# A change to a kernel

A Trainium2 kernel in raw Bass. Each change is traced through the code before it is run; then its result is given, and at the end why.

## The inputs

From the reference program:

~~~python
kernel_name = 'mk_adaln_d1_jaxref_r8_e8f9ed'
~~~

The reference program's inputs, by name, type and shape:

~~~text
L0_attn_x: float32 [8, 256, 128]
L0_attn_W_qkv: float32 [384, 128]
L0_attn_W_o: float32 [128, 128]
L0_ffn_W1: float32 [128, 512]
L0_ffn_b1: float32 [512]
L0_ffn_W2: float32 [512, 128]
L0_ffn_b2: float32 [128]
L0_ffn_ln_gamma: float32 [128]
L0_ffn_ln_beta: float32 [128]
L0_ffn_Wr: float32 [128, 8]
L0_ffn_br: float32 [8]
L0_c: float32 [8, 128]
L0_wmod: float32 [128, 768]
~~~

## The kernel

This version passes the check below. Parts that the changes do not touch are left out, as marked.

~~~python
from contextlib import ExitStack
import math
import numpy as np
import concourse.bass as bass
from concourse import mybir
F32 = mybir.dt.float32
BF16 = mybir.dt.bfloat16
U32 = mybir.dt.uint32
ALU = mybir.AluOpType
ACT = mybir.ActivationFunctionType
AX = mybir.AxisListType
P = 128
B, S, D = 8, 256, 128
NH, HD = 16, 8
NBLK = S // P
FF = 512
NC = FF // P
NE = 8
G = 4
HG = NH // G
NPART = 3
R_PROD = NPART * NPART * HD
R_BIAS = 6
R_MAX = 2
R_S = R_PROD + R_BIAS
R_E = R_S + R_MAX
E_LAG = 6
T_FIRST = -10
AT_N1, AT_T, AT_QK, AT_SPLIT, AT_V = -10, -8, -7, -6, -5
AT_NMT = G
OWN_SPLIT = 2
AT_OT, AT_Y = E_LAG + G + 1, E_LAG + G + 2
NBITS = 31
NEG = -1.0e30
EPS = 1e-5
ROTS = 4
# ... lines 37 to 51 stand in the diff
L_STEP = 34
F1_ORDER = (0, 2, 1, 3, 4, 5, 6, 7)
F1_LATE = F1_ORDER[2:]
F1_STEPS = {36: (0,), 37: (1,), 38: (2, 3)}
NF = 4
assert len(SLOT) == NBITS and SLOT[-1] < W1_STEP
NPAIR = B // 2
POOL_SETS = 18
def alone(n):
    return 0 <= SLOT[n] < E_LAG or (SLOT[n] >= E_LAG and (SLOT[n] % G == 2 or SLOT[n] % G == 3 and SLOT[n] < H_STEP[0]))
def adaln_block(nc, x, w_qkv, w_o, w1, b1, w2, b2, gamma, beta, wr, br, c, wmod,
                k_const, q_const, ident_c, probe_c, parts_dram, rows_dram, out):
    with ExitStack() as ctx:
        def sb(name, shape, dt=F32):
            return ctx.enter_context(nc.sbuf_tensor(name, shape, dt))
        def sem(name):
            return ctx.enter_context(nc.semaphore(name))
# ... lines 69 to 71 left out
        ones_b = sb("ones_b", [P, P], BF16)
# ... lines 73 to 78 left out
        w2_sb = sb("w2_sb", [P, NC, D])
        w1p = sb("w1p", [P, FF])
        w2p = sb("w2p", [P, NC, D])
# ... lines 82 to 87 left out
        vecs = sb("vecs", [NC + 3, P])
        cols = sb("cols", [P, NC + 3])
        colsa = sb("colsa", [P, NC + 3])
        b1p = sb("b1p", [P, NC])
# ... lines 92 to 109 left out
        Qs = sb("Qs", [P, ROTS, NH, S], BF16)
# ... lines 111 to 114 left out
        nmT = sb("nmT", [2 * NH, 2, S], BF16)
# ... lines 116 to 144 left out
        hid = sb("hid", [P, 2, NC, 4 * P])
# ... lines 146 to 149 left out
        rmask = hid.rearrange("p a c t -> p (a c t)").bitcast(BF16).rearrange("p (m k c t) -> p m k c t", m=2, k=2, c=NC)[:, 1]
        rtmp = sb("rtmp", [P, NC])
        yt_flat = yt.rearrange("p a i d -> p (a i d)")
        ahead = [t[:, 0].rearrange("p h t -> p (h t)").bitcast(F32).rearrange("p (c t) -> p c t", c=NC) for t in (Qs, Ks)]
# ... lines 154 to 161 left out
        banks = [ctx.enter_context(nc.psum_tensor(f"bank{i}", [P, 512], F32)) for i in range(8)]
        psS, psE, psO, psU, psQ, psX = banks[0:2], banks[2:4], banks[4], banks[5], banks[6], banks[7]
        x_in = [sem(f"x_in{b}") for b in range(B)]
        names = ["qkvw_in", "c_in", "ident_in", "wmod_in", "vec_in", "w1_in", "w2_in", "bc_in", "probe_in", "mask_set",
                 "pool_set", "dve_set", "act_set", "pe_set",
                 "ln_stat", "ln_rstd", "neg_mean", "n1_done", "t_done", "h1_done", "qk_done", "v_done", "v_out",
                 "hi_done", "res_done", "mid_done", "split_done", "s_done", "max_done", "nmT_done", "nm_split", "nmr_done", "nm_self",
# ... lines 169 to 173 left out
                 "f1_done", "raw_act", "raw_dve", "f2_done", "gelu_done", "y_read", "ob_done", "pert_done", "b1p_done",
                 "b1abs_done", "b1m_done", "b1rank", "b2m_done", "b2rank", "b2p_done", "dve_self", "pool_self", "act_self"]
# ... lines 176 to 180 left out
        group_in = [sem(f"group_in{i}") for i in range(G)]
        stored = [sem(f"stored{i}") for i in range(2)]
        mrow_in = [sem(f"mrow_in{i}") for i in range(2)]
# ... lines 184 to 186 left out
        ROT = lambda b: b % ROTS
        def batch_at(t, offset):
            k = t - offset
            return k // G if k % G == 0 and 0 <= k // G < B else None
        def lagged(t, lag):
            k = t - lag
            return (k // G, k % G, k) if 0 <= k < B * G else (None, None, None)
# ... lines 194 to 197 left out
        def signs_through(n):
            return sum(3 if alone(k) else 2 for k in range(n + 1))
        SETS = {}
        count = 0
        for name, k in (("sil1", 1), ("sil2", 1), ("silu", 1), ("wq", 1), ("wk", 1), ("wv", 1), ("wo", 1), ("sa", 1),
                        ("modT", 1), ("absg", 1), ("maxg", 1), ("sgn", 1), ("sgn2", 1), ("gates", 1), ("cb", 1),
                        ("rows", 1), ("cols", 1), ("wrg", 1), ("beta", 1), ("gs", 1), ("all", 1)):
# ... lines 205 to 207 left out
        def _(sp):
            def fixed_rows(r):
                sp.dma_start(Qs[R_PROD:R_S, r].rearrange("r h t -> r (h t)"), q_const).then_inc(const_in[r], 16)
                sp.dma_start(Ks[R_PROD:R_E, r].rearrange("r h t -> r (h t)"), k_const).then_inc(const_in[r], 16)
            sp.dma_start(c_in[:, :], c).then_inc(q["c_in"], 16)
            sp.dma_start(x_all[:, 0], x[0].rearrange("(i p) d -> p i d", p=P)).then_inc(x_in[0], 16)
            sp.dma_start(wmod_sb[:, :], wmod).then_inc(q["wmod_in"], 16)
            fixed_rows(0)
            sp.dma_start(x_all[:, 1], x[1].rearrange("(i p) d -> p i d", p=P)).then_inc(x_in[1], 16)
            sp.dma_start(vecs[0:NC, :], b1.rearrange("(c p) -> c p", p=P)).then_inc(q["vec_in"], 16)
            for r, vec in enumerate((b2, gamma, beta)):
                sp.dma_start(vecs[NC + r:NC + r + 1, :], vec.rearrange("(a n) -> a n", a=1)).then_inc(q["vec_in"], 16)
            sp.dma_start(probe.rearrange("p n c -> p (n c)"), probe_c.partition_broadcast(P)).then_inc(q["probe_in"], 16)
            sp.dma_start(wr_sb[:, :], wr).then_inc(q["vec_in"], 16)
            sp.dma_start(br_bc[:, :], br.partition_broadcast(P)).then_inc(q["vec_in"], 16)
            sp.dma_start(w1_sb[:, :], w1).then_inc(q["w1_in"], 16)
            sp.dma_start(w2_sb[:, :, :], w2.rearrange("(c p) d -> p c d", p=P)).then_inc(q["w2_in"], 16)
            sp.dma_start(x_all[:, 2], x[2].rearrange("(i p) d -> p i d", p=P)).then_inc(x_in[2], 16)
            def bias_rows():
                sp.dma_start(b1_bc[:, :], b1.partition_broadcast(P)).then_inc(q["bc_in"], 16)
                sp.dma_start(b2_bc[:, :], b2.partition_broadcast(P)).then_inc(q["bc_in"], 16)
            def block_in(k):
                sp.dma_start(x_all[:, k], x[k].rearrange("(i p) d -> p i d", p=P)).then_inc(x_in[k], 16)
            def rows_to_dram():
                sp.wait_ge(q["dve_set"], SETS["rows"])
                sp.dma_start(rows_dram, rows[:, :, :]).then_inc(q["rows_out"], 16)
            def gate_rows():
                sp.wait_ge(q["rows_out"], 16)
                sp.dma_start(rows_bc[:, :, 0, :], rows_dram[:, 0, :].partition_broadcast(P)).then_inc(q["gate_in"], 16)
            def other_rows(i):
                bs = slice(i * B // ROW_DMAS, (i + 1) * B // ROW_DMAS)
                for b in range(bs.start, bs.stop):
                    sp.dma_start(rows_bc[:, b, 1:4, :], rows_dram[b, 1:4, :].partition_broadcast(P)).then_inc(rows_in[i], 16)
            def write_parts(b):
                i = b % 2
                sp.wait_ge(q["split_done"], b + 1)
                sp.dma_start(parts_dram[b, 0:6].rearrange("s p t -> p s t"), part8[:, i]).then_inc(part_w[i], 16)
                sp.dma_start(parts_dram[b, 6:8].rearrange("s p t -> p s t"), part8[:, i, 3:5]).then_inc(part_w[i], 16)
            def stack(b):
                i = b % 2
                if b >= ROTS:
                    sp.wait_ge(q["e_done"], 3 * G * (b - ROTS + 1))
                sp.wait_ge(part_w[i], 32 * (b // 2 + 1))
                for g in range(G if b == 0 else 1):
                    hs = slice(HG * g, HG * (g + 1)) if b == 0 else slice(0, NH)
                    for stack_t, first, turn in ((Qs, 0, 0), (Ks, NPART, P * S)):
                        part = parts_dram[b, first:first + NPART].rearrange("s (d h) t -> (s d) (h t)", d=HD)
                        three = bass.AP(tensor=part.tensor, offset=part.offset + hs.start * S,
# ... lines 256 to 261 stand in the diff
            write_parts(1)
            fixed_rows(1)
            block_in(3)
            stack(1)
            block_in(4)
            gate_rows()
# ... lines 268 to 287 stand in the diff
            for k in range(2):
                sp.wait_ge(q["ob_done"], NPAIR + k)
                sp.dma_start(out[B - 2 + k].rearrange("(i t) d -> t i d", t=P),
                             ob[:, (NPAIR - 1) % 2, NBLK * k:NBLK * (k + 1)]).then_inc(stored[(NPAIR - 1) % 2], 16)
            sp.wait_ge(stored[0], 16 * 2)
            sp.wait_ge(stored[1], 16 * 3)
        @block.gpsimd
        def _(gp):
            gp.memset(ones_b[:, :], 1.0).then_inc(q["pool_set"], 1)
            gp.memset(ones_f[:, :], 1.0).then_inc(q["pool_set"], 1)
            gp.memset(mask5[:, 0:HG, :], 0.0).then_inc(q["pool_set"], 1)
            gp.memset(mhalf[:, :], -0.5).then_inc(q["pool_set"], 1)
            for i in range(4):
                gp.memset(Vx[:, i], 1.0).then_inc(q["pool_set"], 1)
            gp.memset(beta_w[:, :], 1.0).then_inc(q["pool_set"], 1)
            low, high = K_STAT - 1, P * FF - K_STAT
            signed = lambda k: 2 * k - P * FF
# ... lines 305 to 345 left out
            def second_rstd(b):
                deviation("ln2_stat", (b,), ve1, mv1, rs1, "ln2_rstd")
            def second_normal(b):
                gp.wait_ge(q["ln2_rstd"], b + 1)
                if b >= 2:
                    gp.wait_ge(q["h2_done"], b - 1)
                for i in range(NBLK):
                    k = NBLK * b + i
                    last = gp.tensor_scalar(n2[:, NBLK * (b % 2) + i, :], x_all[:, b, i, :], mv1[:, k, 0:1], rs1[:, k:k + 1],
                                            op0=ALU.subtract, op1=ALU.mult)
                last.then_inc(q["n2_done"], 1)
# ... lines 357 to 369 left out
            def bias_masks(i):
                gp.wait_ge(q["b1abs_done"], 1)
                gp.tensor_scalar(rmask[:, i % 2, i // 2], b1a[:, :], colsa[:, i // 2:i // 2 + 1], None,
                                 op0=(ALU.is_gt, ALU.is_lt)[i % 2]).then_inc(q["b1m_done"], 1)
            for t in range(T_FIRST, T_END):
                b, g, e = lagged(t, E_LAG)
                if b is not None:
                    for j in range(3):
                        gp.wait_ge(q["exp_done"], 3 * e + j + 1)
                        if j == 0:
                            v = PT[:, e % 2, 0].rearrange("p (h q) -> p h q", h=HG)
                        else:
                            v = PT[:, e % 2, j].rearrange("p (h q) -> p h q", h=2)[:, :, 0:P]
                        gp.affine_select(out=v, in_=v, compare_op=ALU.is_ge, fill=0.0, base=0,
                                         pattern=[[0, v.shape[1]], [1, P]], channel_multiplier=-1).then_inc(q["sel_done"], 1)
                if t - 1 in LN1_AT:
                    b = LN1_AT[t - 1]
                    rstd(NBLK * b, NBLK * (b + 1), b + 1)
                b = batch_at(t, AT_N1)
                if b:
                    normal(b)
                b = batch_at(t, AT_SPLIT)
                if b is not None and b >= OWN_SPLIT:
                    lower_parts(b)
                if 0 <= t - WO_STEP < B:
# ... lines 395 to 410 stand in the diff
                    router_ln(p)
                c_exp(p)
        @block.scalar
        def _(act):
            act.dma_start(ident[:, :], ident_c).then_inc(q["ident_in"], 16)
            act.dma_start(wqkv_in[:, :, :], w_qkv.rearrange("(j p) d -> p j d", p=P)).then_inc(q["qkvw_in"], 16)
            act.dma_start(wo_in[:, :], w_o).then_inc(q["qkvw_in"], 16)
            act.wait_ge(q["pe_set"], 1)
            act.activation(c_e[:, :], psQ[:, 0:B], ACT.Exp, scale=-1.0).then_inc(q["act_set"], 1)
            def magnitudes():
                act.wait_ge(q["w1_in"], 16)
# ... lines 422 to 430 stand in the diff
                    return
                u = 3 * e + j
                act.wait_ge(q["e_done"], u + 1)
                if e >= 2 and j == 0:
                    act.wait_ge(q["pv_done"], e - 1)
                act.activation(PT[:, e % 2, j], psE[u % 2][:, :], ACT.Exp).then_inc(q["exp_done"], 1)
            def sign_count(n, col, w):
                act.wait_ge(q["cand_done"], n + 1)
                if n:
                    act.wait_ge(q["tot_done"], n)
                act.activation(msk[:, col], w[:, :], ACT.Sign, bias=cand[:, col:col + 1].bitcast(F32),
                               scale=-(1.0 - 2.0 ** -24), accum_out=acc[:, col:col + 1]).then_inc(q["m_act"], 1)
            def c_act_h(p):
                act.wait_ge(q["h2T_psum"], p + 1)
                if p >= 2:
                    act.wait_ge(q["f1_done"], 4 * (F1_ORDER.index(2 * p - 3) + 1))
                    act.wait_ge(q["lgT_done"], p - 1)
                act.activation(h2T[:, p % 2], (psE[1] if p >= 2 else psQ)[:, :], ACT.Copy).then_inc(q["h2T_done"], 1)
            def c_act_l(p):
# ... lines 450 to 452 left out
                act.activation(lgT[:, :], (psE[1] if p else psX)[0:NE, :], ACT.Copy).then_inc(q["lgT_out"], 1)
            def gelus(n):
                p, w = n // 2, n % 2
                for ch in range(NC):
                    if n == 0 and ch == 0:
                        act.wait_ge(q["raw_act"], NC)
                    elif n == 2 and ch == 0:
                        act.wait_ge(q["raw_dve"], NC)
                    elif n in F1_LATE:
                        act.wait_ge(q["f1_done"], 4 * F1_ORDER.index(n) + ch + 1)
                    if ch == 0 and n in F1_LATE[2:]:
                        act.wait_ge(q["f2_done"], F1_LATE[F1_LATE.index(n) - 2] + 1)
                    if n == 1 and ch == 0:
                        act.wait_ge(q["b1p_done"], 1)
                    bias = b1p[:, ch:ch + 1] if w else cols[:, ch:ch + 1]
                    source = psF[ch][:, :] if n in F1_LATE else hid_of(n)[:, ch, :]
                    act.activation(hid_of(n)[:, ch, :], source, ACT.Gelu_apprx_tanh, bias=bias).then_inc(q["gelu_done"], 1)
            for t in range(T_FIRST, T_END):
                n = sel_bit(t)
                b = batch_at(t - 1, AT_OT)
                if b is not None:
# ... lines 474 to 476 left out
                    act.activation(AT[:, :], psX[:, 0:S], ACT.Copy).then_inc(q["at_out"], 1)
                if n is not None:
                    sign_count(n, 2, w1a)
                if n is not None:
                    sign_count(n, 3, w2a)
                    if alone(n):
                        sign_count(n, 1, w2a)
                b = batch_at(t - 1, AT_T)
                if b is not None:
# ... lines 486 to 492 left out
                b = batch_at(t - 1, AT_QK)
                if b is not None:
# ... lines 495 to 501 left out
                b = batch_at(t - 1, AT_V)
                if b is not None:
# ... lines 504 to 506 left out
                    if b >= 4:
                        act.wait_ge(q["pv_done"], G * (b - 3))
# ... lines 509 to 513 left out
                n, ch = AHEAD.get(t - 1, (None, None))
                if n == 0:
                    act.wait_ge(q["f1_done"], ch + 1)
                    act.activation(hid_of(0)[:, ch, :], psQ[:, :], ACT.Copy).then_inc(q["raw_act"], 1)
                if t == L_STEP + 1:
                    c_act_l(0)
                exp_unit(t, 0)
                if t >= B * G:
                    exp_unit(t, 1)
                b = batch_at(t, AT_NMT)
                if b is not None:
                    act.wait_ge(q["nmT_done"], b + 1)
                    if b >= 2:
                        act.wait_ge(mrow_in[b % 2], 16 * (b // 2))
                    act.activation(nmT[:, b % 2, :], psO[0:2 * NH, 0:S], ACT.Copy).then_inc(q["nmr_done"], 1)
                b, g, e = lagged(t, E_LAG + 1)
                if b is not None:
                    act.wait_ge(q["pv_done"], e + 1)
                    if e >= 2:
                        act.wait_ge(q["ut_done"], e - 1)
# ... lines 534 to 542 stand in the diff
            for n in range(1, 2 * NPAIR):
                gelus(n)
                if n == 1:
                    c_act_l(1)
                elif n in (3, 5):
                    c_act_h((n + 1) // 2)
                    c_act_l((n + 1) // 2)
        @block.tensor
        def _(pe):
            mm = nc.tensor.matmul
            tr = nc.tensor.transpose
            pe.wait_ge(q["c_in"], 16)
            pe.wait_ge(q["ident_in"], 16)
            tr(psQ[:, 0:B], c_in[:, :], ident[0:B, 0:B]).then_inc(q["pe_set"], 1)
            pe.wait_ge(q["qkvw_in"], 32)
            for j in range(3):
                tr(psS[0][:, j * P:(j + 1) * P], wqkv_in[:, j, :], ident[:, :])
# ... lines 560 to 562 left out
            for j in range(2):
                last = mm(psE[0][:, j * B:(j + 1) * B], wmod_sb[:, j * D:(j + 1) * D], c_s[:, :], start=True, stop=True)
            last.then_inc(q["pe_set"], 1)
            mm(psE[1][0:B, 0:512], c_s[:, :], wmod_sb[:, 2 * D:6 * D], start=True, stop=True).then_inc(q["pe_set"], 1)
            def vectors():
                pe.wait_ge(q["vec_in"], 16 * 6)
                tr(psS[1][:, 0:NC + 3], vecs[:, :], ident[0:NC + 3, 0:NC + 3]).then_inc(q["pe_set"], 1)
            def router_sums():
                pe.wait_ge(q["pool_set"], POOL_SETS)
                pe.wait_ge(q["dve_set"], SETS["beta"])
                mm(psO[:, 0:NE], beta_w[:, :], wrg[:, :], start=True, stop=True)
                mm(psO[:, NE:2 * NE], woTg[:, 0, :], wr_sb[:, :], start=True, stop=True).then_inc(q["pe_set"], 1)
            def s_unit(t, j):
                b, g, m = lagged(t, 0)
                if b is None:
                    return
                u, r, bank = 3 * m + j, ROT(b), psS[(3 * m + j) % 2]
                if m == 0 and j == 0:
                    pe.wait_ge(q["mask_set"], 2)
                    pe.wait_ge(q["dve_set"], SETS["cols"])
# ... lines 583 to 591 left out
                if j == 0:
                    mm(bank[:, :], mask5[:, HG, :], mask5[:, 0:HG, :].rearrange("p h k -> p (h k)"), start=True, stop=False, skip_group_check=True)
                    for i in range(HG):
                        h = HG * g + i
                        last = mm(bank[:, i * P:(i + 1) * P], Qs[0:R_S, r, h, 0:P], Ks[0:R_S, r, h, 0:P],
                                  start=False, stop=True, skip_group_check=True)
                else:
                    mm(bank.rearrange("p (h k) -> p h k", h=2)[:, :, P:S], mask5[:, HG, :], mask5[:, 0:2, :],
                       start=True, stop=False, skip_group_check=True)
                    for i in range(2):
                        h = HG * g + 2 * (j - 1) + i
                        last = mm(bank[:, i * S:(i + 1) * S], Qs[0:R_S, r, h, P:S], Ks[0:R_S, r, h, :],
                                  start=False, stop=True, skip_group_check=True)
                last.then_inc(q["s_done"], 1)
            def e_unit(t, j):
                b, g, e = lagged(t, E_LAG)
                if b is None:
                    return
                u, r, bank = 3 * e + j, ROT(b), psE[(3 * e + j) % 2]
                if g == 0 and j == 0:
                    pe.wait_ge(mrow_in[b % 2], 16 * (b // 2 + 1))
                if u >= 2:
                    pe.wait_ge(q["exp_done"], u - 1)
                if j == 0:
                    for i in range(HG):
                        h = HG * g + i
                        last = mm(bank[:, i * P:(i + 1) * P], Ks[0:R_E, r, h, P:S], Qs[0:R_E, r, h, P:S],
                                  start=True, stop=True, skip_group_check=True)
                else:
                    for i in range(2):
                        h = HG * g + 2 * (j - 1) + i
                        last = mm(bank[:, i * S:(i + 1) * S], Ks[0:R_E, r, h, 0:P], Qs[0:R_E, r, h, :],
                                  start=True, stop=True, skip_group_check=True)
                last.then_inc(q["e_done"], 1)
            def pv(t):
                b, g, e = lagged(t, E_LAG + 1)
                if b is None:
# ... lines 629 to 636 left out
                if batch_at(t, AT_NMT) is not None:
                    pe.wait_ge(q["nmr_done"], batch_at(t, AT_NMT) + 1)
                pt0 = PT[:, e % 2, 0].rearrange("p (h q) -> p h q", h=HG)
                for i in range(HG):
                    h = HG * g + i
                    mm(psO[32 * i:32 * i + 32, 0:S], Vx[:, b % 4, 0, h, :],
                       PT[:, e % 2, 1 + i // 2, (i % 2) * S:(i % 2 + 1) * S], start=True, stop=False,
                       skip_group_check=True)
                for i in range(HG):
                    h = HG * g + i
                    last = mm(psO[32 * i:32 * i + 32, P:S], Vx[:, b % 4, 1, h, :], pt0[:, i, :],
                              start=False, stop=True, skip_group_check=True)
                last.then_inc(q["pv_done"], 1)
            def ut(t):
                b, g, e = lagged(t, E_LAG + 1)
                if b is None:
# ... lines 653 to 659 left out
            free_x = [None]
            def claim_x(reader):
                if free_x[0]:
                    pe.wait_ge(*free_x[0])
                free_x[0] = reader
            def c_pe_h(p):
# ... lines 666 to 668 left out
                elif p == 1:
                    pe.wait_ge(q["raw_act"], NC)
# ... lines 671 to 675 left out
            def c_pe_l(p):
                pe.wait_ge(q["h2T_done"], p + 1)
                if p == 0:
                    claim_x((q["lgT_out"], 1))
                elif p == 1:
                    pe.wait_ge(q["exp_done"], 3 * G * B)
                mm((psE[1] if p else psX)[0:NE, :], wrg[:, :], h2T[:, p % 2], start=True, stop=True).then_inc(q["lgT_done"], 1)
            def c_pe_t(p):
                pe.wait_ge(q["lgT_out"], p + 1)
                claim_x((q["lg_read"], p + 1))
                for i in range(4):
                    last = tr(psX[:, i * NE:(i + 1) * NE], lgT[:, i * P:(i + 1) * P], ident[0:NE, 0:NE])
                last.then_inc(q["lg_psum"], 1)
            def f1_ahead(n, ch):
                bank = {(2, 1): psS[0], (2, 2): psS[1]}.get((n, ch), psQ)
                if ch == 0:
                    pe.wait_ge(q["h2T_done"], n // 2 + 1)
                elif n == 0:
                    pe.wait_ge(q["raw_act"], ch)
                elif ch < 3:
                    pe.wait_ge(q["max_done"], 3 * G * B)
                else:
                    pe.wait_ge(q["raw_dve"], 1)
                mm(bank[:, :], w1_sb[:, ch * P:(ch + 1) * P], h2T[:, n // 2], start=True, stop=True).then_inc(q["f1_done"], 1)
            def f1(n, chunks=range(NC)):
# ... lines 701 to 706 left out
                for ch in chunks:
                    if n != F1_LATE[0]:
                        pe.wait_ge(q["gelu_done"], 4 * F1_LATE[F1_LATE.index(n) - 1] + ch + 1)
                    elif ch < 3:
                        pe.wait_ge(q["raw_dve"], ch + 2)
                    else:
                        pe.wait_ge(q["exp_done"], 3 * G * B)
                    mm(psF[ch][:, :], wt[:, ch * P:(ch + 1) * P], h2T[:, p % 2], start=True, stop=True).then_inc(q["f1_done"], 1)
            def f2(n):
# ... lines 716 to 723 left out
                for i in range(4):
                    if n == 2 * NPAIR - 1 and i == 2:
                        last.then_inc(q["f2_done"], 1)
                        claim_x(None)
                        bank = psX
                    for ch in range(NC):
                        last = mm(bank[:, i * P:(i + 1) * P], hid_of(n)[:, ch, i * P:(i + 1) * P], wt[:, ch, :],
                                  start=(ch == 0), stop=(ch == NC - 1), skip_group_check=True)
                last.then_inc(q["f2_done"], 1)
            def total(n):
                if n is None:
                    return
                pe.wait_ge(q["m_dve"], n + 1)
                pe.wait_ge(q["m_act"], signs_through(n))
                claim_x((q["cond_done"], n + 1))
                mm(psX[:, 0:4], ones_f[:, :], acc[:, :], start=True, stop=True).then_inc(q["tot_done"], 1)
            for t in range(T_FIRST, T_END):
                n = sel_bit(t)
                s_unit(t, 0)
                e_unit(t, 0)
                e_unit(t, 1)
                b = batch_at(t, AT_NMT)
                if b is not None:
                    pe.wait_ge(q["nm_split"], b + 1)
                    if b == 0:
                        pe.wait_ge(q["dve_set"], SETS["all"])
                    if t > E_LAG + 1:
                        pe.wait_ge(q["u_done"], min(t - E_LAG - 1, B * G))
# ... lines 752 to 762 stand in the diff
                    f1_ahead(*AHEAD[t])
                e_unit(t, 2)
                ut(t)
                b = batch_at(t, AT_OT)
                if b is not None:
                    claim_x((q["at_out"], b + 1))
                    pe.wait_ge(q["a_done"], G * (b + 1))
                    for i in range(NBLK):
                        last = tr(psX[:, i * P:(i + 1) * P], A[:, b % 2, i, :], ident[:, :])
                    last.then_inc(q["at_done"], 1)
                b = batch_at(t, AT_Y)
                if b is not None:
                    claim_x((q["x2_done"], b + 1))
                    pe.wait_ge(q["wog_done"], b + 1)
                    for i in range(NBLK):
                        last = mm(psX[:, i * P:(i + 1) * P], AT[:, i * P:(i + 1) * P], woTg[:, b, :], start=True, stop=True)
                    last.then_inc(q["y_done"], 1)
                b = batch_at(t, AT_T)
                if b is not None:
# ... lines 782 to 789 left out
                b = batch_at(t, AT_QK)
                if b is not None:
                    pe.wait_ge(q["h1_done"], b + 1)
                    for a in range(2):
                        last = mm(psQ[:, a * S:(a + 1) * S], wqkT[:, a, :], h1T[:, b % 2], start=True, stop=True)
                    last.then_inc(q["qk_done"], 1)
                b = batch_at(t, AT_V)
                if b is not None:
                    pe.wait_ge(q["res_done"], b + 1)
                    for i in range(NBLK):
                        last = mm(psQ[:, i * P:(i + 1) * P], h1T[:, b % 2, i * P:(i + 1) * P], wvT[:, :], start=True, stop=True)
                    last.then_inc(q["v_done"], 1)
                if t == VEC_STEP:
                    vectors()
                if t == VEC_STEP + 1:
                    router_sums()
                if t == BIAS_STEP:
# ... lines 807 to 821 stand in the diff
                    f1_ahead(*AHEAD[t])
                if t == L_STEP:
                    c_pe_l(0)
                if t == FFN_STEP - 1:
                    c_pe_t(0)
                if t in F1_STEPS:
                    f1(1, F1_STEPS[t])
            f2(0)
            c_pe_l(1)
            f1(3)
            c_pe_t(1)
            f2(1)
            c_pe_h(2)
            f2(2)
            c_pe_l(2)
            f1(4)
            c_pe_t(2)
# ... lines 839 to 850 left out
        def _(v):
# ... lines 852 to 898 left out
            def vector_columns():
                v.wait_ge(q["pe_set"], 5)
                ds(ve.tensor_copy(cols[:, :], psS[1][:, 0:NC + 3]))
                v.wait_ge(q["dve_set"], SETS["cols"])
                ds(ve.tensor_scalar(wrg[:, :], wr_sb[:, :], cols[:, NC + 1:NC + 2], None, op0=ALU.mult))
                ds(ve.tensor_copy(woTg[:, 0, :], cols[:, NC + 2:NC + 3].broadcast_to([P, P])))
# ... lines 905 to 914 left out
            def dve_counts(n):
                v.wait_ge(q["cand_done"], n + 1)
                for col, w in ((0, w1a),) if alone(n) else ((0, w1a), (1, w2a)):
# ... lines 918 to 920 left out
            def decide(n):
                v.wait_ge(q["tot_done"], n + 1)
                ve.tensor_tensor(cond[:, :], psX[:, 0:4], ktab[:, int(alone(n)), :], op=ALU.is_le).then_inc(q["cond_done"], 1)
# ... lines 924 to 931 left out
            def maxima(t, j):
                b, g, m = lagged(t, 0)
                if b is None:
                    return
                v.wait_ge(q["s_done"], 3 * m + j + 1)
                bank = psS[(3 * m + j) % 2]
                if j == 0:
                    ve.tensor_reduce(nmax[:, b % 2, 0, HG * g:HG * (g + 1)], bank.rearrange("p (h k) -> p h k", h=HG),
                                     axis=AX.X, op=ALU.max, negate=True).then_inc(q["max_done"], 1)
                else:
                    h = HG * g + 2 * (j - 1)
                    ve.tensor_reduce(nmax[:, b % 2, 1, h:h + 2], bank.rearrange("p (h k) -> p h k", h=2),
                                     axis=AX.X, op=ALU.max, negate=True).then_inc(q["max_done"], 1)
            def split_maxima(b):
# ... lines 946 to 950 left out
                v.wait_ge(q["max_done"], 3 * G * (b + 1))
# ... lines 952 to 954 left out
            def second_stats(b):
                v.wait_ge(q["x2_done"], b + 1)
                for i in range(NBLK):
                    last = ve.bn_stats(st1[:, NBLK * b + i, :], x_all[:, b, i, :])
                then_self(last)
                for i in range(NBLK):
                    last = ve.bn_aggr(mv1[:, NBLK * b + i, :], st1[:, NBLK * b + i, :])
                last.then_inc(q["ln2_stat"], 1)
            def second_use(b):
                v.wait_ge(q["n2_done"], b + 1)
                v.wait_ge(rows_in[b * ROW_DMAS // B], 32)
                dst = h2[:, b // 2, NBLK * (b % 2):NBLK * (b % 2 + 1), :]
                for r, src in ((2, n2[:, NBLK * (b % 2):NBLK * (b % 2 + 1), :]), (3, dst)):
                    last = ve.tensor_tensor(dst, src, rows_bc[:, b, r, :].unsqueeze(1).broadcast_to([P, NBLK, D]),
                                            op=ALU.mult if r == 2 else ALU.add)
                    if r == 2:
                        then_self(last)
                last.then_inc(q["h2_done"], 1)
            def router_stats(b):
                v.wait_ge(q["h2_done"], b + 1)
                for i in range(NBLK):
                    last = ve.bn_stats(st1[:, NBLK * b + i, :], h2[:, b // 2, NBLK * (b % 2) + i, :])
                then_self(last)
                for i in range(NBLK):
                    last = ve.bn_aggr(mv3[:, NBLK * b + i, :], st1[:, NBLK * b + i, :])
                last.then_inc(q["ln3_stat"], 1)
            def router_logits(p):
# ... lines 982 to 987 left out
                ve.tensor_tensor(lg[:, :, :], psX[:, 0:4 * NE].rearrange("p (i e) -> p i e", i=4), lt[:, :, :],
# ... lines 989 to 1009 left out
            def combine(n):
# ... lines 1011 to 1015 left out
                else:
                    pieces = ((psU, range(2)), (psX, range(2, 4)))
# ... lines 1018 to 1035 left out
            def find_tiers(a, top, bot):
                t0, t1 = msk[:, 0], msk[:, 1]
                v.wait_ge(q["cand_done"], NBITS + 1)
                then_self(ve.tensor_scalar(t0, a, top.bitcast(F32), None, op0=ALU.is_ge))
                then_self(ve.scalar_tensor_tensor(t1, a, bot.bitcast(F32), t0, op0=ALU.is_le, op1=ALU.is_gt))
                then_self(ve.tensor_tensor(t1, t1, t0, op=ALU.subtract))
            def perturb(w, dst):
                then_self(ve.scalar_tensor_tensor(dst, w, 0.8, msk[:, 1], op0=ALU.mult, op1=ALU.mult))
                ve.tensor_tensor(dst, dst, w, op=ALU.add).then_inc(q["pert_done"], 1)
            def tiers(low, high, w, dst, tmp, k, done):
                then_self(ve.tensor_scalar(tmp, high, float(k - 1), None, op0=ALU.is_le))
                then_self(ve.scalar_tensor_tensor(dst, low, float(k - 1), tmp, op0=ALU.is_le, op1=ALU.is_gt))
                then_self(ve.tensor_tensor(dst, dst, tmp, op=ALU.subtract))
                then_self(ve.scalar_tensor_tensor(dst, w, 0.8, dst, op0=ALU.mult, op1=ALU.mult))
                ve.tensor_tensor(dst, dst, w, op=ALU.add).then_inc(q[done], 1)
            def bias_sizes():
                v.wait_ge(q["bc_in"], 32)
# ... lines 1053 to 1060 stand in the diff
                    last = ve.tensor_scalar(b2m[:, k], b2a[:, :], colsa[:, NC:NC + 1], None, op0=op)
                last.then_inc(q["b2m_done"], 1)
            def perturb_b2():
                v.wait_ge(q["b2rank"], 1)
                tiers(psX[:, 0:P], psX[:, P:2 * P], b2_bc[:, :], b2p_bc[:, :], b2t[:, :], K_B2, "b2p_done")
            for t in range(T_FIRST, T_END):
                n = sel_bit(t)
                k, ch = AHEAD.get(t - 1, (None, None))
                if k == 2:
                    v.wait_ge(q["f1_done"], NC + ch + 1)
# ... lines 1071 to 1077 stand in the diff
                if t == SLOT[0] - 1:
                    first_cand()
                    dve_counts(0)
# ... lines 1081 to 1086 stand in the diff
                    v.wait_ge(q["hi_done"], b + 1)
                    if b:
                        v.wait_ge(q["split_done"], b)
                    pq = psQ.rearrange("p (a t) -> p a t", a=2)
                    ve.tensor_tensor(resid[:, :, :], pq, part8[:, i, 0:4:3, :], op=ALU.subtract).then_inc(q["res_done"], 1)
                    if b < OWN_SPLIT:
                        v.wait_ge(q["res_done"], b + 1)
                        ve.tensor_copy(part8[:, i, 1:5:3, :], resid[:, :, :]).then_inc(q["mid_done"], 1)
                        v.wait_ge(q["mid_done"], b + 1)
# ... lines 1096 to 1101 stand in the diff
                b, g, e = lagged(t, E_LAG + 1)
                if b is not None:
                    v.wait_ge(q["ut_done"], e + 1)
                    ve.reciprocal(rden[:, :, :], psU[:, 0:S].rearrange("p (i h r) -> p i h r", i=NBLK, h=HG)[:, :, :, HD]
                                  ).then_inc(q["rd_done"], 1)
                    v.wait_ge(q["rd_done"], e + 1)
                    if g == 0 and b >= 2:
                        v.wait_ge(q["at_done"], b - 1)
                    pu = psU[:, 0:S].rearrange("p (i h r) -> p i h r", i=NBLK, h=HG)
                    ve.tensor_tensor(A[:, b % 2, :, HG * HD * g:HG * HD * (g + 1)].rearrange("p i (h d) -> p i h d", h=HG),
                                     pu[:, :, :, 0:HD], rden[:, :, :].unsqueeze(3).broadcast_to([P, NBLK, HG, HD]),
                                     op=ALU.mult).then_inc(q["a_done"], 1)
                b = batch_at(t, AT_Y)
                if b is not None:
# ... lines 1116 to 1121 stand in the diff
                    make_rows()
                if t == VEC_STEP:
                    vector_columns()
                if t == VEC_STEP + 1:
                    router_constants()
                if t == SIZE_STEP:
                    bias_sizes()
                if t == BIAS_STEP - 1:
# ... lines 1130 to 1137 stand in the diff
                if t == W1_STEP + 1:
                    perturb(w1_sb[:, :], w1p[:, :])
                if t == W2_STEP:
                    find_tiers(w2a[:, :], cur[:, 1:2], cur[:, 3:4])
                if t == W2_STEP + 1:
# ... lines 1143 to 1152 stand in the diff
            for n in range(2 * NPAIR):
                combine(n)
                p = n // 2 + 1
                if p < NPAIR:
                    (router_weights if n % 2 else router_logits)(p)
def slopes():
    start = 2 ** (-2 ** (-(math.log2(NH) - 3)))
    return np.asarray([start * start ** i for i in range(NH)], np.float32)
def bf16_bits(a):
    return (np.ascontiguousarray(a, np.float32).view(np.uint32) >> 16).astype(np.uint16)
def probes():
    bits = [1 << (NBITS - 1 - n) for n in range(NBITS)]
    p = np.array([[b, b - 1 if alone(n) else b, b - 1, b - 1] for n, b in enumerate(bits)], np.uint32)
    flips = [p[n + 1] ^ p[n + 2] for n in range(NBITS - 2)] + [p[NBITS - 1]]
    return np.concatenate([p[0:2], np.array(flips, np.uint32)]).reshape(-1)
def constants():
    rest = slopes()
    sp = []
    for _ in range(3):
        part = (rest.view(np.uint32) & 0xFFFF0000).view(np.float32)
        sp.append(part)
# ... lines 1174 to 1177 left out
    for i in range(3):
        kc[i] = sp[i][:, None]
        qc[i] = pos[None, :]
        kc[3 + i] = pos[None, :]
        qc[3 + i] = -sp[i][:, None]
# ... lines 1183 to 1201 left out
~~~

## The check

Each version is built for the chip and then run in the instruction-level simulator with its race detector on. The run must end, and the outputs must be finite and agree with the reference within bounds. A version can fail by a data race, a semaphore race, a deadlock, NaN or inf, wrong values, a read of memory that it has not written, or a refusal by the build. The simulator fills memory that was never written with NaN and refuses most reads of bytes that still belong to an earlier tile.

## Change 1, to the kernel above

~~~diff
--- before.py
+++ after.py
@@ -37,15 +37,21 @@
 K_STAT = int(P * FF * 0.1 / 2)
 K_B1 = int(FF * 0.1 / 2)
 K_B2 = int(D * 0.1 / 2)
-ROWS_STEP, VEC_STEP, SIZE_STEP, BIAS_STEP, WO_STEP = -7, -4, 7, 20, 5
+ROWS_STEP, VEC_STEP, SIZE_STEP, BIAS_STEP, WO_STEP = -7, -4, 6, 38, 5
 ROW_DMAS = 4
 T_END = AT_Y + G * (B - 1) + 1
 LN1_AT = {-9: 1, -4: 2, 1: 3, 5: 4, 9: 5, 13: 6, 17: 7}
-AT_STAT2, AT_NORM2, AT_H2, AT_STAT3 = AT_Y, AT_Y + 1, AT_Y + 2, AT_Y + 4
-RSTD3_AT = {22: 0, 33: 1, 37: 2}
-W1_STEP, W2_STEP = 32, 38
+AT_STAT2, AT_STAT3 = AT_Y, AT_Y + 4
+LATE = 5
+RSTD2_AT = {AT_Y + G * b + (b >= LATE): b for b in range(B - 1)}
+NORM2_AT = {AT_Y + G * b + 1 + (b >= LATE): b for b in range(B - 1)}
+H2_AT = {AT_Y + G * b + 2 + (b >= LATE): b for b in range(B - 1)}
+RSTD3_AT = {22: 0, 30: 1, 38: 2}
+W1_STEP, W2_STEP = 33, 38
 SLOT = [t for t in range(-3, B * G) if t not in (16, 20, 24, 28)]
-B1_AT, B1_USE = (8, 9, 12, 13, 16, 17, 20, 21), 24
+B1_AT, B1_USE = (8, 9, 12, 13, 16, 17, 20, 21), 28
+B1_RANKS = {22: (0,), 23: (1,), 24: (2, 3), 25: (4,), 26: (5,), 27: (6, 7)}
+B1_COLS = P * NC - 2 * NC
 FFN_STEP = E_LAG + B * G
 H_STEP = (25, 30)
 AHEAD = {26: (0, 0), 27: (0, 1), 28: (0, 2), 29: (0, 3), 31: (2, 0), 32: (2, 1), 33: (2, 2), 34: (2, 3)}
@@ -256,6 +262,9 @@
                                         ap=[list(part.ap[0]), [turn, NPART], [1, (hs.stop - hs.start) * S]])
                         sp.dma_start(stack_t[0:R_PROD, ROT(b), hs].rearrange("r h t -> r (h t)"),
                                      three).then_inc(stack_in[ROT(b)] if b else group_in[g], 16)
+            def max_rows(b):
+                sp.wait_ge(q["nmr_done"], b + 1)
+                sp.dma_start(Qs[R_S:R_E, ROT(b)], nmT[:, b % 2, :]).then_inc(mrow_in[b % 2], 16)
             write_parts(0)
             stack(0)
             rows_to_dram()
@@ -268,20 +277,25 @@
             bias_rows()
             fixed_rows(2)
             write_parts(2)
+            max_rows(0)
             stack(2)
             block_in(5)
             other_rows(0)
             fixed_rows(3)
             write_parts(3)
+            max_rows(1)
             stack(3)
             block_in(6)
             block_in(7)
             other_rows(1)
             for b in range(4, B):
                 write_parts(b)
+                max_rows(b - 2)
                 stack(b)
                 if b < 6:
                     other_rows(b - 2)
+            max_rows(B - 2)
+            max_rows(B - 1)
             for p in range(NPAIR - 1):
                 sp.wait_ge(q["ob_done"], p + 1)
                 sp.dma_start(out[2 * p:2 * p + 2].rearrange("b (i t) d -> t (b i) d", t=P), ob[:, p % 2]).then_inc(stored[p % 2], 16)
@@ -395,16 +409,15 @@
                     gate(t - WO_STEP)
                 if t in B1_AT:
                     bias_masks(B1_AT.index(t))
-                b = batch_at(t, AT_NORM2)
-                if b is not None:
-                    second_normal(b)
-                b = batch_at(t, AT_STAT2)
-                if b is not None:
-                    second_rstd(b)
+                if t in NORM2_AT:
+                    second_normal(NORM2_AT[t])
+                if t in RSTD2_AT:
+                    second_rstd(RSTD2_AT[t])
                 if t in RSTD3_AT:
                     router_ln(RSTD3_AT[t])
                 if t == FFN_STEP:
                     c_exp(0)
+            second_rstd(B - 1)
             second_normal(B - 1)
             for p in range(1, NPAIR):
                 if p == NPAIR - 1:
@@ -422,9 +435,6 @@
                 act.activation(w1a[:, :], w1_sb[:, :], ACT.Abs).then_inc(q["act_set"], 1)
                 act.wait_ge(q["w2_in"], 16)
                 act.activation(w2a[:, :], w2_sb.rearrange("p c d -> p (c d)"), ACT.Abs).then_inc(q["act_set"], 1)
-            def max_rows(b):
-                act.wait_ge(q["nmr_done"], b + 1)
-                act.dma_start(Qs[R_S:R_E, ROT(b)], nmT[:, b % 2, :]).then_inc(mrow_in[b % 2], 16)
             def exp_unit(t, j):
                 b, g, e = lagged(t, E_LAG)
                 if b is None:
@@ -534,9 +544,6 @@
                     act.activation(U[:, e % 2], psO[:, 0:S], ACT.Copy).then_inc(q["u_done"], 1)
                 if t < B * G:
                     exp_unit(t, 1)
-                b = batch_at(t, AT_NMT)
-                if b is not None:
-                    max_rows(b)
                 exp_unit(t, 2)
                 if t == FFN_STEP:
                     gelus(0)
@@ -752,11 +759,13 @@
                     for i in range(NBLK):
                         last = mm(psO[0:2 * NH, i * P:(i + 1) * P], nmHL[:, b % 2, i, :], mask5[:, HG, :], start=True, stop=True)
                     last.then_inc(q["nmT_done"], 1)
+                if n is not None and t < E_LAG:
+                    total(n)
                 s_unit(t, 1)
-                if n is not None and not alone(n):
+                if n is not None and not alone(n) and t >= E_LAG:
                     total(n)
                 pv(t)
-                if n is not None and alone(n):
+                if n is not None and alone(n) and t >= E_LAG:
                     total(n)
                 s_unit(t, 2)
                 if t in AHEAD and t >= B * G:
@@ -807,15 +816,17 @@
                     pe.wait_ge(q["b2m_done"], 1)
                     claim_x((q["b2p_done"], 1))
                     mm(psX[:, 0:2 * P], ones_b[:, :], b2m.rearrange("p a d -> p (a d)"), start=True, stop=True).then_inc(q["b2rank"], 1)
-                if t == B1_USE:
+                if t in B1_RANKS:
                     pe.wait_ge(q["b1m_done"], 2 * NC)
-                    claim_x((q["b1p_done"], 1))
-                    for k in range(2):
-                        for ch in range(NC):
-                            for j in range(NC):
-                                last = mm(psX[:, k * NC + ch:k * NC + ch + 1], rmask[:, k, j, ch * P:(ch + 1) * P], ones_b[:, 0:1],
-                                          start=(j == 0), stop=(j == NC - 1), skip_group_check=True)
+                    pe.wait_ge(*free_x[0])
+                    for m in B1_RANKS[t]:
+                        k, ch = divmod(m, NC)
+                        for j in range(NC):
+                            last = mm(psX[:, B1_COLS + m:B1_COLS + m + 1], rmask[:, k, j, ch * P:(ch + 1) * P], ones_b[:, 0:1],
+                                      start=(j == 0), stop=(j == NC - 1), skip_group_check=True)
                     last.then_inc(q["b1rank"], 1)
+                    if t == B1_USE - 1:
+                        claim_x((q["b1p_done"], 1))
                 if t in H_STEP:
                     c_pe_h(H_STEP.index(t))
                 if t in AHEAD and t < B * G:
@@ -1053,8 +1064,8 @@
                 absolute(colsa[:, :], cols[:, :])
                 absolute(b1a[:, :], b1_bc[:, :]).then_inc(q["b1abs_done"], 1)
             def perturb_b1():
-                v.wait_ge(q["b1rank"], 1)
-                tiers(psX[:, 0:NC], psX[:, NC:2 * NC], cols[:, 0:NC], b1p[:, :], rtmp[:, :], K_B1, "b1p_done")
+                v.wait_ge(q["b1rank"], len(B1_RANKS))
+                tiers(psX[:, B1_COLS:B1_COLS + NC], psX[:, B1_COLS + NC:B1_COLS + 2 * NC], cols[:, 0:NC], b1p[:, :], rtmp[:, :], K_B1, "b1p_done")
             def b2_masks():
                 then_self(absolute(b2a[:, :], b2_bc[:, :]))
                 for k, op in enumerate((ALU.is_gt, ALU.is_lt)):
@@ -1071,7 +1082,8 @@
                     bank = {1: psS[0], 2: psS[1]}.get(ch, psQ)
                     ve.tensor_copy(hid_of(2)[:, ch, :], bank[:, :]).then_inc(q["raw_dve"], 1)
                 maxima(t, 0)
-                maxima(t, 1)
+                if t >= E_LAG:
+                    maxima(t, 1)
                 if n is not None:
                     decide(n)
                     next_cand(n)
@@ -1081,6 +1093,8 @@
                 if n is not None and n + 1 < NBITS:
                     dve_counts(n + 1)
                     after_next(n)
+                if t < E_LAG:
+                    maxima(t, 1)
                 b = batch_at(t, AT_SPLIT)
                 if b is not None:
                     i = b % 2
@@ -1096,6 +1110,8 @@
                         ve.tensor_tensor(part8[:, i, 2:6:3, :], resid[:, :, :], part8[:, i, 1:5:3, :],
                                          op=ALU.subtract).then_inc(q["split_done"], 1)
                 maxima(t, 2)
+                if t == B1_USE:
+                    perturb_b1()
                 b = batch_at(t + 1, AT_NMT)
                 if b is not None:
                     split_maxima(b)
@@ -1116,6 +1132,14 @@
                     v.wait_ge(q["y_done"], b + 1)
                     ve.tensor_tensor(x_all[:, b], x_all[:, b], psX[:, 0:S].rearrange("p (i d) -> p i d", i=NBLK),
                                      op=ALU.add).then_inc(q["x2_done"], 1)
+                b = batch_at(t, AT_STAT2)
+                if b is not None:
+                    second_stats(b)
+                if t in H2_AT:
+                    second_use(H2_AT[t])
+                b = batch_at(t, AT_STAT3)
+                if b is not None:
+                    router_stats(b)
                 if t in LN1_AT:
                     ln1(LN1_AT[t])
                 if t == ROWS_STEP:
@@ -1130,8 +1154,6 @@
                     b2_masks()
                 if t == BIAS_STEP:
                     perturb_b2()
-                if t == B1_USE:
-                    perturb_b1()
                 flat = lambda a: a.rearrange("p c d -> p (c d)")
                 if t == W1_STEP:
                     find_tiers(w1a[:, :], cur[:, 2:3], cur[:, 0:1])
@@ -1143,10 +1165,6 @@
                     perturb(flat(w2_sb), flat(w2p))
                 if t == FFN_STEP:
                     router_logits(0)
-                for at, work in ((AT_STAT2, second_stats), (AT_H2, second_use), (AT_STAT3, router_stats)):
-                    b = batch_at(t, at)
-                    if b is not None:
-                        work(b)
             second_use(B - 1)
             router_stats(B - 1)
             router_weights(0)
~~~

### Trace

1. The hunks, in order.
 - Constants: `SIZE_STEP` 7→6, `BIAS_STEP` 20→38, `W1_STEP` 32→33, `B1_USE` 24→28. New tables `RSTD2_AT`, `NORM2_AT`, `H2_AT`, `B1_RANKS`, and `B1_COLS` = 512-8 = 504.
 - SP: `max_rows` (nmT → Qs rows R_S:R_E, `nmr_done`, `mrow_in`) is issued here.
 - Pool: second-norm steps come from the tables, and `second_rstd(B - 1)` follows the loop.
 - ACT: `max_rows` is removed.
 - PE: `total` moves before `s_unit(t, 1)` for t < 6. The b1 ranks spread over t = 22..27 in psX columns 504..511.
 - DVE: `maxima(t, 1)` moves for t < 6, `perturb_b1` moves to t = 28 after `maxima(t, 2)`, its wait becomes 6, and the stats/use work moves earlier in the step.

2. Derived values: T_END = 12+28+1 = 41, so t runs -10..40. FFN_STEP = 6+32 = 38. SLOT has 35-4 = 31 entries and ends at 31, below W1_STEP = 33, so the assertion holds.

3. Max rows on SP. Could the new wait block a stack that its own producer needs? `nmr_done` b+1 comes at t = 4b+4. `max_rows(0)` (t=4) precedes `stack(2)`, needed at t=8. `max_rows(1)` (t=8) precedes `stack(3)`, needed at t=12. In the loop, `max_rows(b-2)` (t=4b-4) precedes `stack(b)`, needed at t=4b. `e_unit` needs the rows at t=4b+6. `block_in(6)` follows `max_rows(1)`, and LN1 for batch 6 is at t=13. No cycle.

4. Could `max_rows(4)` overwrite Qs[R_S:R_E, 0] while batch 0 `e_unit` reads it? It is issued at loop b=6, after `stack(4)`, which waited `q["e_done"], 3 * G * (b - ROTS + 1)` = 12. For b = 5, 6 and 7 the same wait gives 24, 36 and 48 first. The nmT half is reused only after `act.wait_ge(mrow_in[b % 2], 16 * (b // 2))`, so one DMA per semaphore is in flight. Closed.

5. Early `total` with late `maxima(t, 1)`, t=0. PE issues `s_unit(0,0)`, then total with its count waits, then `s_unit(0,1)`. DVE runs `maxima(0,0)`, decide, counts, `maxima(0,1)`. Decide needs only total, which is ahead of unit 1. The counts for n were made one step before, and ACT's signs sit early in its step. At t=4 the nmT matmuls stand before total, so ACT can leave its step 4. `max_done` still rises in unit order. Closed.

6. Rank columns in psX. Total writes columns 0:4, and OT and Y write 0:256. The full-width `c_pe_l(0)` is at t=34, after the read at 28. A later start=True clears bits and not data, as the Trainium skill's PSUM page states, and each group of four matmuls runs consecutively on PE. Data in 504..511 survives.

7. Who reads psX while the ranks are written? `pe.wait_ge(*free_x[0])` waits for the last reader.
 - t=22: `cond_done`, from the same DVE step.
 - t=23: `at_out` 4, which ACT makes near the head of step 24, needing nothing later from PE.
 - t=24: `x2_done` 4, from DVE step 24, whose printed inputs are already issued.
 - t=25, 26: `cond_done`.
 - t=27: `at_out` 5. Then the claim `(q["b1p_done"], 1)` is recorded.
 At t=28 Y waits for b1p. DVE reaches `perturb_b1` after `maxima(28, 2)`, whose matmul precedes Y on PE, and b1rank reached 6 at t=27. Closed.

8. rmask lies in the hid half with index 1. Its masks end at Pool t=21, and PE waits `b1m_done` 8. Reads now last until t=27, when ACT begins `hid_of(0)`. The definition of `hid_of` is left out, so this is not judged.

9. Second-norm chain. Early: rstd(0) 12, normal(0) 13, use(0) 14. Middle: rstd(4) 28, normal 29, use 30. Late: stats(5) 32, rstd 33, normal 34, use 35, router stats 36. Batch 6: 36, 37, 38, 39, 40. Batch 7 is at t=40, then after the loops. `router_ln(1)` at 30 has stats from 24 and 28, and `router_ln(2)` at 38 has 32 and 36. `h2_done` b-1 for normal(6) is 5, given at t=30. No cycle.

10. The b2 ranks at t=38. Which claim on psX is open when PE arrives? PE step 34, `c_pe_l(0)`, claims `lgT_out`. Step 35 OT claims `at_out`, step 36 Y claims `x2_done` 7. Step 37 ends with `if t == FFN_STEP - 1: c_pe_t(0)`, whose `claim_x((q["lg_read"], p + 1))` leaves free_x[0] = (lg_read, 1). At t=38 there is no OT (39), Y (40) or total before `if t == BIAS_STEP:`. So `claim_x((q["b2p_done"], 1))` issues `pe.wait_ge(lg_read, 1)` ahead of the matmul that increments `b2rank`.

11. Who meets lg_read 1? The transposed logits in psX[:, 0:32] are read by `router_logits`: `ve.tensor_tensor(lg[:, :, :], psX[:, 0:4 * NE]...`. Its increment is on a left-out line, but that is the printed read this claim guards. Pair 0 is called only under `if t == FFN_STEP: router_logits(0)`, DVE step 38. The calls after the loop are for p ≥ 1.

12. Does DVE get there? In step 38, `if t == BIAS_STEP: perturb_b2()` stands earlier than `if t == FFN_STEP`. `perturb_b2` opens with `v.wait_ge(q["b2rank"], 1)`. DVE waits for PE's rank matmul, PE waits for lg_read, and lg_read lies behind DVE's wait in the same stream. At BIAS_STEP = 20 the open claim was another one, so no cycle existed. Could another engine free it? The psX logits have no other printed reader, and nothing else printed makes `b2rank`. The cycle holds on every schedule.

13. Is step 38 reached? `b2_masks` at DVE 37 needs b2_bc only, loaded long before. `c_pe_t(0)` needs `lgT_out` 1, made by ACT at t=35. Steps 3 to 9 show no earlier stall on the printed lines.

14. Weighing: the SP move, the spread ranks and the reordered maxima close. The b2 rank step moved onto the same step as the router logits forms a two-engine cycle, PE on `lg_read` and DVE on `b2rank`, independent of timing. The forecast is a deadlock at t=38. The only reservations are the unseen increment line of `lg_read` and the unseen `hid_of`.

Verdict before the run: it deadlocks (chance of passing: 4 in 100).

### Result

The version deadlocked.

~~~text
DeadlockException: Deadlock detected!
simulate(): machine quiescent with 18 timeline(s) still parked — deadlock:
  core 0 I-1317: parked on SemWait { wait: SyncWait { sync_type: semaphore, id: 149, ant_name: Some("at_done"), wait_mode: sem_ge_imm, wait_value: Some(8), wait_reg: None }, receive_overhead_ns: 4 }
  core 0 I-168: parked on SemWait { wait: SyncWait { sync_type: semaphore, id: 182, ant_name: Some("ob_done"), wait_mode: sem_ge_imm, wait_value: Some(1), wait_reg: None }, receive_overhead_ns: 0 }
  core 0 I-3079: parked on SemWait { wait: SyncWait { sync_type: semaphore, id: 173, ant_name: Some("lg_read"), wait_mode: sem_ge_imm, wait_value: Some(1), wait_reg: None }, receive_overhead_ns: 29 }
  core 0 I-4219: parked on SemWait { wait: SyncWait { sync_type: semaphore, id: 189, ant_name: Some("b2rank"), wait_mode: sem_ge_imm, wait_value: Some(1), wait_reg: None }, receive_overhead_ns: 7 }
[cut]
~~~

## Trying a fix

Steps 10 to 12 of the trace found this. The message parks I-3079 on `lg_read` at 1, the wait PE meets before the b2 ranks, and I-4219 on `b2rank` at 1, the opening wait of `perturb_b2`. `at_done` 8 and `ob_done` 1 are followers; the message is cut thereafter. The ranks need a step before `c_pe_t(0)`.

~~~diff
--- before.py
+++ after.py
@@ -38,5 +38,5 @@
 K_B1 = int(FF * 0.1 / 2)
 K_B2 = int(D * 0.1 / 2)
-ROWS_STEP, VEC_STEP, SIZE_STEP, BIAS_STEP, WO_STEP = -7, -4, 6, 38, 5
+ROWS_STEP, VEC_STEP, SIZE_STEP, BIAS_STEP, WO_STEP = -7, -4, 6, 37, 5
 ROW_DMAS = 4
 T_END = AT_Y + G * (B - 1) + 1
~~~

At t=37 the rank matmul comes before `c_pe_t(0)` and waits for `x2_done` 7, given in DVE step 36. DVE step 37 needs `ut` from earlier in the same PE step, then serves `b2p_done`, which releases the logits read at 38. The masks move to 36, still after the bias loads. No count changes. What remains is an unseen alias of the b2 buffers or of `hid_of`, or a race the deadlock hid; these weigh moderately. Chance of passing: 83 in 100.

The patched version passed the check.

The pass confirms that putting the b2 ranks at 37, ahead of `c_pe_t(0)`, cures the cycle; it was not run on a chip. It gives up step 38: the masks run at 36, and `c_pe_t(0)` now waits for `b2p_done`. That the rank matmul at 37 waits for `x2_done` 7 rests on the left-out head of `f1`, which PE runs in step 36 after the claim of Y. "The ranks need a step before `c_pe_t(0)`" is too strong: at 38, the printed lines also allow `router_logits(0)` ahead of `perturb_b2()` on DVE.

## Why change 1 failed

The deciding rule comes from the code: each engine meets its waits in stream order, and a claim on `psX` first waits for the reader that the previous claim recorded. Before the change, with `BIAS_STEP` at 20, the open claim on the printed lines was (`x2_done`, 3), which DVE raises in step 20 ahead of `perturb_b2`; PE's `AT_T` work of that step, after Y, is on left-out lines. A chip would hang too (not run): the Trainium skill's hang page lists unsatisfiable semaphore waits as a cause.

The trace in hindsight. The forecast was right. Step 12 decided it, on the claim found in step 10 and the reader in step 11. Two statements are false, without effect on the verdict. Step 13 says that `b2_masks` needs `b2_bc` only, but it also reads `colsa[:, NC:NC + 1]`, which DVE itself writes in `bias_sizes` at step 6. Step 10 says that step 37 ends with `c_pe_t(0)`, but `F1_STEPS` has the key 37, so `f1(1, F1_STEPS[t])` follows it in that step. The left-out head of `f1` could have held a claim, which step 10 did not weigh; the parked `lg_read` wait confirms its result. Step 11 rested on a left-out increment line of `lg_read`; the deadlock fits its reading. Step 8 left `hid_of` open; the patched version keeps those lines, so the check found no race there, though that says nothing of a chip.

To carry over. When a step constant moves so that the order of work on a shared PSUM bank changes, find the claim left open on that bank. Then check that whatever clears that claim does not itself wait, directly or through other engines, for the new claimant's result.
